# A change to a kernel

A Trainium2 kernel in Tile for eight cores. Each change is traced through the code before it is run; then its result is given, and at the end why.

## The inputs

From the reference program:

~~~python
kernel_name = 'mk_cond_seq_d2_seqx_r2_c563f6'
~~~

The reference program's inputs, by name, type and shape, before any split over the cores:

~~~text
x: bfloat16 [8, 512, 512]
cond_2048: bfloat16 [8, 1024]
mask_BxSx1_fk1: bfloat16 [8, 512, 1]
mask_BxS_ff1: bfloat16 [8, 512]
L0_cond_ln_w: bfloat16 [512]
L0_cond_ln_b: bfloat16 [512]
L0_cond_Wq: bfloat16 [512, 512]
L0_cond_bq: bfloat16 [512]
L0_cond_Wk: bfloat16 [512, 512]
L0_cond_bk: bfloat16 [512]
L0_cond_Wv: bfloat16 [512, 512]
L0_cond_bv: bfloat16 [512]
L0_cond_W_emb: bfloat16 [1024, 1024]
L0_cond_b_emb: bfloat16 [1024]
L0_cond_ln2_w: bfloat16 [512]
L0_cond_ln2_b: bfloat16 [512]
L0_cond_W_out: bfloat16 [512, 512]
L0_cond_b_out: bfloat16 [512]
L1_cond_norm_w: bfloat16 [512]
L1_cond_norm_b: bfloat16 [512]
L1_cond_q_w: bfloat16 [512, 512]
L1_cond_q_b: bfloat16 [512]
L1_cond_k_w: bfloat16 [512, 512]
L1_cond_k_b: bfloat16 [512]
L1_cond_v_w: bfloat16 [512, 512]
L1_cond_v_b: bfloat16 [512]
L1_cond_emb_w: bfloat16 [1024, 1024]
L1_cond_emb_b: bfloat16 [1024]
L1_cond_sb_norm_w: bfloat16 [512]
L1_cond_sb_norm_b: bfloat16 [512]
L1_cond_out_w: bfloat16 [512, 512]
L1_cond_out_b: bfloat16 [512]
~~~

## The kernel

This version passes the check below.

~~~python
from concourse import bass, mybir
from concourse.libnrt import PhysicalAddress, get_dma_mask_from_physical, logical_to_physical_core_id
BF = mybir.dt.bfloat16
F32 = mybir.dt.float32
ALU = mybir.AluOpType
ACTF = mybir.ActivationFunctionType
AX = mybir.AxisListType
P = 128
T = 512
D = 512
NT = 4
EPS = 1e-5
def input_shard_spec():
    b = ("core_a", "core_b", "hbm")
    return {
        "x": (b, None, None),
        "cond_2048": (b, None),
        "mask_BxSx1_fk1": (b, None, None),
        "mask_BxS_ff1": (b, None),
    }
SAFE_LO, SAFE_HI = 1e-30, 1e30
SAFE_SCORE2 = 3600.0
def kernel(tc, ins, outs):
    nc = tc.nc
    out = outs[0]
    V, S, G, PE = nc.vector, nc.scalar, nc.gpsimd, nc.tensor
    branch_engines = [mybir.EngineType.PE, mybir.EngineType.DVE, mybir.EngineType.Activation]
    import contextlib
    with contextlib.ExitStack() as ctx:
        cst = ctx.enter_context(tc.sbuf_pool(name="cst", bufs=1))
        wp = ctx.enter_context(tc.sbuf_pool(name="wp", bufs=1))
        act = ctx.enter_context(tc.sbuf_pool(name="act", bufs=1))
        rot = ctx.enter_context(tc.sbuf_pool(name="rot", bufs=2))
        fbk = ctx.enter_context(tc.sbuf_pool(name="fbk", bufs=1))
        psA = ctx.enter_context(tc.psum_pool(name="psA", bufs=2))
        psB = ctx.enter_context(tc.psum_pool(name="psB", bufs=4))
        def bank(dt=F32):
            if dt == F32:
                return psB.tile([P, 512], F32, name="bk", tag="bk")
            return psB.tile([P, 1024], BF, name="bkh", tag="bk")
        x_sb = act.tile([P, NT, D], BF, name="x_sb")
        xd = ins["x"][0].rearrange("(t p) d -> p t d", p=P)
        for t in range(NT):
            nc.sync.dma_start(out=x_sb[:, t, :], in_=xd[:, t, :])
        where = {}
        def load_rows(rows, names, eng, pos):
            p0 = 0
            for name in names:
                v = ins[name]
                if name == "mask_BxSx1_fk1":
                    v = v[0].rearrange("s o -> (s o)")
                elif len(v.shape) == 2:
                    v = v[0]
                r = v.shape[0] // P
                eng.dma_start(out=rows[p0:p0 + r, :], in_=v.rearrange("(r p) -> r p", p=P))
                where[name] = (pos + p0, r)
                p0 += r
            return p0
        rowsA = cst.tile([16, P], BF, name="rowsA")
        rowsB = cst.tile([64, P], BF, name="rowsB")
        NA = load_rows(rowsA, ["L0_cond_ln_w", "L0_cond_ln_b", "mask_BxSx1_fk1", "L0_cond_bq"], nc.scalar, 0)
        def load_w(name, eng, pieces=2, tag=None):
            w = wp.tile([P, 4, D], BF, name="w_" + name, tag=tag or name)
            src = ins[name].rearrange("(c p) d -> p c d", p=P)
            step = 4 // pieces
            for i in range(pieces):
                eng.dma_start(out=w[:, i * step:(i + 1) * step, :], in_=src[:, i * step:(i + 1) * step, :])
            return w
        def load_bc(ap, name, eng):
            t_ = cst.tile([P, D], BF, name=name)
            eng.dma_start(out=t_[:], in_=ap.to_broadcast([P, D]))
            return t_
        wk0 = load_w("L0_cond_Wk", nc.sync)
        m0bc = load_bc(ins["mask_BxSx1_fk1"].rearrange("o s q -> o (s q)"), "m0bc", nc.sync)
        wv0 = load_w("L0_cond_Wv", nc.sync, 1)
        bv0 = load_bc(ins["L0_cond_bv"].rearrange("(o d) -> o d", o=1), "bv0", nc.sync)
        wq0 = load_w("L0_cond_Wq", nc.sync, 1)
        bo0 = load_bc(ins["L0_cond_b_out"].rearrange("(o d) -> o d", o=1), "bo0", nc.sync)
        m1bc = load_bc(ins["mask_BxS_ff1"][:, :], "m1bc", nc.sync)
        bv1 = load_bc(ins["L1_cond_v_b"].rearrange("(o d) -> o d", o=1), "bv1", nc.sync)
        NB = load_rows(rowsB, ["mask_BxS_ff1", "cond_2048", "L0_cond_ln2_w", "L0_cond_ln2_b", "L0_cond_b_emb",
                               "L1_cond_norm_w", "L1_cond_norm_b", "L1_cond_q_b", "L1_cond_k_b",
                               "L1_cond_sb_norm_w", "L1_cond_sb_norm_b", "L1_cond_emb_b"], nc.sync, NA)
        def load_emb(name, eng):
            w = wp.tile([P, 8, 2 * D], BF, name="we_" + name)
            src = ins[name].rearrange("(c p) d -> p c d", p=P)
            for i in range(4):
                eng.dma_start(out=w[:, 2 * i:2 * i + 2, :], in_=src[:, 2 * i:2 * i + 2, :])
            return w
        we0 = load_emb("L0_cond_W_emb", nc.sync)
        wo0 = load_w("L0_cond_W_out", nc.sync, 1)
        bq0r = cst.tile([1, D], BF, name="bq0r")
        nc.sync.dma_start(out=bq0r[:], in_=ins["L0_cond_bq"].rearrange("(o d) -> o d", o=1))
        we1 = load_emb("L1_cond_emb_w", nc.sync)
        wq1 = load_w("L1_cond_q_w", nc.sync, 1)
        wk1 = load_w("L1_cond_k_w", nc.sync, 1)
        wv1 = load_w("L1_cond_v_w", nc.sync, 1)
        bo1 = load_bc(ins["L1_cond_out_b"].rearrange("(o d) -> o d", o=1), "bo1", nc.sync)
        wo1 = load_w("L1_cond_out_w", nc.sync, 1, "L0_cond_Wk")
        region1 = tc.manual_schedule(engines={mybir.EngineType.PE, mybir.EngineType.Activation, mybir.EngineType.DVE,
                                              mybir.EngineType.Pool})
        ctx1 = contextlib.ExitStack()
        ctx1.enter_context(region1)
        warm = cst.tile([P, D], BF, name="warm")
        V.memset(warm[:], 0.0)
        mhalf = cst.tile([P, NT], F32, name="mhalf")
        V.memset(mhalf[:], -0.5)
        ones1 = cst.tile([1, P], BF, name="ones1")
        V.memset(ones1[:], 1.0)
        onesc = cst.tile([P, 1], BF, name="onesc")
        V.memset(onesc[:], 1.0)
        mean = cst.tile([P, P], BF, name="mean")
        V.memset(mean[:], 1.0 / P)
        tiny = cst.tile([P, 1], F32, name="tiny")
        S.activation(out=tiny[:], in_=mhalf[:, 0:1], func=ACTF.Exp)
        ident = cst.tile([P, P], BF, name="ident")
        G.memset(ident[:], 1.0)
        G.affine_select(out=ident[:], in_=ident[:], compare_op=ALU.is_equal, fill=0.0, base=0,
                        pattern=[[-1, P]], channel_multiplier=1)
        pair = cst.tile([P, 2], BF, name="pair")
        G.memset(pair[:], 0.0)
        for hh in range(2):
            G.memset(pair[64 * hh:64 * hh + 64, hh:hh + 1], 1.0)
        heads = cst.tile([P, 4], BF, name="heads")
        G.memset(heads[:], 0.0)
        for h in range(4):
            G.memset(heads[32 * h:32 * h + 32, h:h + 1], 1.0)
        att_bd = cst.tile([P, 4, P], BF, name="att_bd")
        V.memset(att_bd[:], 0.0)
        def keep_busy(n):
            wps = bank()
            for i in range(n):
                PE.matmul(wps[:], lhsT=warm[:, :P], rhs=warm[:], start=True, stop=True)
        keep_busy(13)
        colA = cst.tile([P, NA], F32, name="colA")
        colB = cst.tile([P, NB], F32, name="colB")
        def columns(rows, n, col):
            colp = bank(BF)
            PE.transpose(colp[:, :n], rows[:n, :], ident[:n, :n])
            S.activation(out=col[:], in_=colp[:, :n], func=ACTF.Copy)
        def cvs(name):
            a, r = where[name]
            return colA[:, a:a + r] if a < NA else colB[:, a - NA:a - NA + r]
        def cv(name, c):
            return cvs(name)[:, c:c + 1]
        class Norm:
            def __init__(self, src, z, tag, zsrc=None, chunks=1):
                self.src, self.z, self.tag, self.chunks = src, z, tag, chunks
                self.zsrc = src if zsrc is None else zsrc
                self.st = rot.tile([P, chunks, 6], F32, name="stt", tag="stt" + tag)
                join(self)
            def moments(self):
                for k in range(self.chunks):
                    self.chunk(k)
            def chunk(self, k):
                w = D // self.chunks
                V.bn_stats(out=self.st[:, k, :], in_=self.src[:, k * w:(k + 1) * w])
            def gathered(self):
                V.bn_aggr(out=self.mv, in_=self.st[:])
            def apply(self, cols=slice(0, D)):
                V.tensor_scalar(out=self.z[:, cols], in0=self.zsrc[:, cols], scalar1=self.mv[:, 0:1], scalar2=self.rs, op0=ALU.subtract, op1=ALU.mult)
        def join(*norms):
            n, tag = len(norms), norms[0].tag
            mv = rot.tile([P, n, 2], F32, name="mv", tag="mv%d" % n + tag)
            rs = rot.tile([P, n], F32, name="rs", tag="rs%d" % n + tag)
            for i, n_ in enumerate(norms):
                n_.all_mv, n_.all_rs = mv, rs
                n_.mv, n_.rs = mv[:, i, :], rs[:, i:i + 1]
        def rstd(norm):
            V.tensor_scalar(out=norm.all_rs[:], in0=norm.all_mv[:, :, 1], scalar1=EPS, scalar2=None, op0=ALU.add)
            G.tensor_tensor(out=norm.all_rs[:], in0=norm.all_rs[:], in1=mhalf[:, :norm.all_rs.shape[1]], op=ALU.pow)
        def stats(*norms):
            join(*norms)
            for f in (Norm.moments, Norm.gathered):
                for n_ in norms:
                    f(n_)
            rstd(norms[0])
        def turned(z, tiles):
            wd = P * len(tiles)
            tps = [bank(BF), bank(BF)]
            for i, t in enumerate(tiles):
                for c in range(4):
                    o = (c % 2) * wd + i * P
                    PE.transpose(tps[c // 2][:, o:o + P], z[:, t, c * P:(c + 1) * P], ident[:])
            return tps
        def transposed(z, w, b, dst, tiles, only_dve=False):
            wd = P * len(tiles)
            n0 = tiles[0] * P
            tps = turned(z, tiles)
            for c in (0, 2, 1, 3):
                src = tps[c // 2][:, (c % 2) * wd:(c % 2 + 1) * wd]
                d = dst[:, c, n0:n0 + wd]
                if c < 2 or only_dve:
                    V.tensor_scalar(out=d, in0=src, scalar1=w(c), scalar2=b(c), op0=ALU.mult, op1=ALU.add)
                else:
                    S.activation(out=d, in_=src, func=ACTF.Identity, scale=w(c), bias=b(c))
        def mask_weight(mbc, name, tag):
            mm = cst.tile([P, 1], F32, name="mm" + tag)
            V.tensor_reduce(out=mm[:], in_=mbc[:], axis=AX.X, op=ALU.max)
            em = cst.tile([P, NT], F32, name="em" + tag)
            V.tensor_scalar(out=em[:], in0=cvs(name), scalar1=mm[:], scalar2=1e6, op0=ALU.subtract, op1=ALU.mult)
            emb = cst.tile([P, NT], BF, name="embb" + tag)
            S.activation(out=emb[:], in_=em[:], func=ACTF.Exp)
            emv = cst.tile([P, NT], F32, name="emv" + tag)
            V.tensor_tensor(out=emv[:], in0=emb[:], in1=cvs(name), op=ALU.mult)
            return mm, emb, emv
        def value_bias(bv, emv, tag):
            bvm = act.tile([P, NT, D], BF, name="bvm" + tag, tag="bvm" + tag)
            for t in range(NT):
                G.tensor_tensor(out=bvm[:, t, :], in0=bv[:], in1=emv[:, t:t + 1].to_broadcast([P, D]), op=ALU.mult)
            return bvm
        def all_true(good, n, total, tag):
            rows = good.shape[0]
            fp = bank()
            PE.matmul(fp[0:1, :n], lhsT=onesc[:rows, :], rhs=good, start=True, stop=True)
            cnt = cst.tile([1, 1], F32, name="cnt" + tag)
            V.tensor_reduce(out=cnt[:], in_=fp[0:1, :n], axis=AX.X, op=ALU.add)
            flag = cst.tile([1, 1], mybir.dt.int32, name="flag" + tag)
            V.tensor_scalar(out=flag[:], in0=cnt[:], scalar1=total - 0.5, scalar2=None, op0=ALU.is_lt)
            return flag
        def unsafe(flag, label, engines=branch_engines):
            return tc.If(nc.values_load(flag[0:1, 0:1], engines=engines, min_val=0, max_val=1), label=label, preferred_fallthrough_block=False)
        def with_bias(src, bo, tag):
            xb = act.tile([P, NT - 1, D], BF, name="xb" + tag, tag="xb")
            for t in range(NT - 1):
                G.tensor_tensor(out=xb[:, t, :], in0=src[:, t, :], in1=bo[:], op=ALU.add)
            return xb
        z0 = act.tile([P, NT, D], BF, name="z0", tag="z")
        xnT = act.tile([P, 4, T], BF, name="xnT", tag="xnT")
        ek = act.tile([P, NT, D], BF, name="ek", tag="e1")
        vv = act.tile([P, NT, D], BF, name="vv", tag="e3")
        eqT = act.tile([P, 4, T], BF, name="eqT", tag="e2")
        sums = cst.tile([P, 36], F32, name="sums")
        rec = cst.tile([P, 36], F32, name="rec")
        y0 = act.tile([P, NT, D], BF, name="y0", tag="e4")
        lnw, lnb = (lambda c: cv("L0_cond_ln_w", c)), (lambda c: cv("L0_cond_ln_b", c))
        def key(t):
            kp = bank()
            for c in range(4):
                PE.matmul(kp[:], lhsT=xnT[:, c, t * P:(t + 1) * P], rhs=wk0[:, c, :], start=(c == 0), stop=(c == 3))
            S.activation(out=ek[:, t, :], in_=kp[:], func=ACTF.Exp)
        def query(j):
            qp = bank()
            for c in range(4):
                PE.matmul(qp[:], lhsT=wq0[:, c, j * P:(j + 1) * P], rhs=xnT[:, c, :], start=(c == 0), stop=(c == 3))
            S.activation(out=eqT[:, j, :], in_=qp[:], func=ACTF.Exp, bias=cv("L0_cond_bq", j))
        def value0(t):
            vp = bank()
            for c in range(4):
                PE.matmul(vp[:], lhsT=xnT[:, c, t * P:(t + 1) * P], rhs=wv0[:, c, :], start=(c == 0), stop=(c == 3))
            V.scalar_tensor_tensor(out=vv[:, t, :], in0=vp[:], scalar=emv0[:, t:t + 1], in1=bvm0[:, t, :], op0=ALU.mult, op1=ALU.add)
        n0 = [Norm(x_sb[:, t, :], z0[:, t, :], "a%d" % t) for t in range(NT)]
        join(n0[0], n0[1])
        join(n0[2], n0[3])
        n0[0].moments()
        n0[1].moments()
        n0[0].gathered()
        n0[1].gathered()
        rstd(n0[0])
        n0[2].moments()
        n0[0].apply()
        n0[1].apply()
        n0[3].moments()
        n0[2].gathered()
        n0[3].gathered()
        rstd(n0[2])
        columns(rowsA, NA, colA)
        transposed(z0, lnw, lnb, xnT, [0, 1])
        n0[2].apply()
        n0[3].apply()
        keep_busy(1)
        key(0)
        transposed(z0, lnw, lnb, xnT, [2, 3])
        mm0, em0, emv0 = mask_weight(m0bc, "mask_BxSx1_fk1", "0")
        bvm0 = value_bias(bv0, emv0, "0")
        key(1)
        key(2)
        key(3)
        value0(0)
        value0(1)
        sp = bank()
        for j in range(4):
            for t in range(NT):
                PE.matmul(sp[:, j:j + 1], lhsT=ek[:, t, j * P:(j + 1) * P], rhs=em0[:, t:t + 1], start=(t == 0), stop=(t == 3))
        V.tensor_copy(out=sums[:, 0:4], in_=sp[:, 0:4])
        V.reciprocal(out=rec[:, 0:4], in_=sums[:, 0:4])
        value0(2)
        value0(3)
        query(0)
        columns(rowsB, NB, colB)
        mm1, em1, emv1 = mask_weight(m1bc, "mask_BxS_ff1", "1")
        bvm1 = value_bias(bv1, emv1, "1")
        sig = cst.tile([P, 8], F32, name="sig")
        S.activation(out=sig[:], in_=cvs("cond_2048"), func=ACTF.Tanh, scale=0.5)
        V.tensor_scalar(out=sig[:], in0=sig[:], scalar1=1.0, scalar2=0.5, op0=ALU.add, op1=ALU.mult)
        silb = cst.tile([P, 8], BF, name="silb")
        V.tensor_tensor(out=silb[:], in0=sig[:], in1=cvs("cond_2048"), op=ALU.mult)
        query(1)
        def mix_k():
            ap_ = bank()
            for j in range(4):
                for t in range(NT):
                    PE.matmul(ap_[:, j * P:(j + 1) * P], lhsT=ek[:, t, j * P:(j + 1) * P], rhs=vv[:, t, j * P:(j + 1) * P],
                              start=(t == 0), stop=(t == 3))
            ap3 = ap_[:].rearrange("p (j l) -> p j l", j=4)
            for hh in range(2):
                sl = slice(64 * hh, 64 * hh + 64)
                V.tensor_tensor(out=att_bd[sl, :, sl], in0=ap3[sl, :, sl],
                                in1=rec[sl, 0:4].unsqueeze(2).to_broadcast([64, 4, 64]), op=ALU.mult)
        def mixed(t):
            yp = bank()
            for j in range(4):
                PE.matmul(yp[:, j * P:(j + 1) * P], lhsT=eqT[:, j, t * P:(t + 1) * P], rhs=att_bd[:, j, :], start=True, stop=True)
            V.tensor_tensor(out=y0[:, t, :].rearrange("p (h d) -> p h d", h=8), in0=yp[:].rearrange("p (h d) -> p h d", h=8),
                            in1=rec[:, 4 + 8 * t:12 + 8 * t].unsqueeze(2).to_broadcast([P, 8, 64]), op=ALU.mult)
        mix_k()
        query(2)
        query(3)
        va = act.tile([P, NT, 16, 33], BF, name="va")
        for t in range(NT):
            G.tensor_copy(out=va[:, t, :, 32:33], in_=em1[:, t:t + 1].unsqueeze(2).to_broadcast([P, 16, 1]))
        keep_busy(2)
        sq_ = bank()
        for j in range(4):
            for t in range(NT):
                o = t * 8 + 2 * j
                PE.matmul(sq_[:, o:o + 2], lhsT=eqT[:, j, t * P:(t + 1) * P], rhs=pair[:], start=True, stop=True)
        V.tensor_copy(out=sums[:, 4:36], in_=sq_[:, 0:32])
        good = cst.tile([P, 36], BF, name="good")
        low = cst.tile([P, 36], BF, name="low")
        V.reciprocal(out=rec[:, 4:36], in_=sums[:, 4:36])
        V.tensor_scalar(out=low[:], in0=sums[:], scalar1=SAFE_LO, scalar2=None, op0=ALU.is_gt)
        V.scalar_tensor_tensor(out=good[:], in0=sums[:], scalar=SAFE_HI, in1=low[:], op0=ALU.is_lt, op1=ALU.mult)
        mixed(0)
        flag0 = all_true(good[:], 36, 36.0 * P, "0")
        mixed(1)
        def condition_half(we, ep, js):
            for j in js:
                for c in range(8):
                    PE.matmul(ep[:, j:j + 1], lhsT=we[:, c, j * P:(j + 1) * P], rhs=silb[:, c:c + 1], start=(c == 0), stop=(c == 7))
        def condition(we, be, tag):
            ep = bank()
            condition_half(we, ep, range(8))
            e = cst.tile([P, 8], F32, name="e" + tag)
            return ep, e, be
        def style_begin(out, t, res, bo, cols):
            PE.matmul(out, lhsT=mean[:], rhs=bo[:, cols], start=True, stop=False)
            PE.matmul(out, lhsT=ident[:], rhs=res[:, t, cols], start=False, stop=False)
        opa = psA.tile([P, 1024], F32, name="opa", tag="st")
        opb = psA.tile([P, 1024], F32, name="opb", tag="st")
        halves = [slice(0, 512), slice(512, 1024)]
        op0 = [(opa, opb)[t // 2][:, halves[t % 2]] for t in range(NT)]
        for t in range(NT):
            style_begin(op0[t], t, x_sb, bo0, slice(0, D))
        with unsafe(flag0, "l0"):
            mb = fbk.tile([1, T], F32, name="mb", tag="f_s")
            V.tensor_scalar(out=mb[:], in0=m0bc[0:1, :], scalar1=mm0[0:1, :], scalar2=1e6, op0=ALU.subtract, op1=ALU.mult)
            mbhi = fbk.tile([1, T], BF, name="mbhi", tag="f_p")
            V.tensor_copy(out=mbhi[:], in_=mb[:])
            mblo = fbk.tile([1, T], BF, name="mblo", tag="f_q")
            V.tensor_tensor(out=mblo[:], in0=mb[:], in1=mbhi[:], op=ALU.subtract)
            fmax = fbk.tile([P, 8], F32, name="fmax", tag="f_max")
            for j in range(4):
                kp = bank()
                for c in range(4):
                    PE.matmul(kp[:], lhsT=wk0[:, c, j * P:(j + 1) * P], rhs=xnT[:, c, :], start=(c == 0), stop=False)
                PE.matmul(kp[:], lhsT=ones1[:], rhs=mbhi[:], start=False, stop=False)
                PE.matmul(kp[:], lhsT=ones1[:], rhs=mblo[:], start=False, stop=True)
                V.tensor_reduce(out=fmax[:, j:j + 1], in_=kp[:], axis=AX.X, op=ALU.max, negate=True)
                fe = fbk.tile([P, T], BF, name="fe", tag="f_e")
                S.activation(out=fe[:], in_=kp[:], func=ACTF.Exp, bias=fmax[:, j:j + 1], accum_out=sums[:, j:j + 1])
                tp = bank(BF)
                for t in range(NT):
                    PE.transpose(tp[:, t * P:(t + 1) * P], fe[:, t * P:(t + 1) * P], ident[:])
                V.tensor_copy(out=ek[:, :, j * P:(j + 1) * P], in_=tp[:, :512].rearrange("p (t d) -> p t d", t=4))
            for t in range(NT):
                qp = bank()
                for c in range(4):
                    PE.matmul(qp[:], lhsT=xnT[:, c, t * P:(t + 1) * P], rhs=wq0[:, c, :], start=(c == 0), stop=False)
                PE.matmul(qp[:], lhsT=ones1[:], rhs=bq0r[:], start=False, stop=True)
                q3 = qp[:].rearrange("p (h d) -> p h d", h=8)
                fm = fbk.tile([P, 8], F32, name="fm", tag="f_max")
                V.tensor_reduce(out=fm[:], in_=q3, axis=AX.X, op=ALU.max)
                fq = fbk.tile([P, D], F32, name="fq", tag="f_q")
                V.tensor_tensor(out=fq[:].rearrange("p (h d) -> p h d", h=8), in0=q3,
                                in1=fm[:].unsqueeze(2).to_broadcast([P, 8, 64]), op=ALU.subtract)
                fe = fbk.tile([P, D], BF, name="feq", tag="f_e")
                S.activation(out=fe[:], in_=fq[:], func=ACTF.Exp)
                V.tensor_reduce(out=sums[:, 4 + 8 * t:12 + 8 * t], in_=fe[:].rearrange("p (h d) -> p h d", h=8), axis=AX.X, op=ALU.add)
                tp = bank(BF)
                for j in range(4):
                    PE.transpose(tp[:, j * P:(j + 1) * P], fe[:, j * P:(j + 1) * P], ident[:])
                V.tensor_copy(out=eqT[:, :, t * P:(t + 1) * P], in_=tp[:, :512].rearrange("p (j n) -> p j n", j=4))
                vp = bank()
                for c in range(4):
                    PE.matmul(vp[:], lhsT=xnT[:, c, t * P:(t + 1) * P], rhs=wv0[:, c, :], start=(c == 0), stop=(c == 3))
                V.tensor_tensor(out=vv[:, t, :], in0=vp[:], in1=bv0[:], op=ALU.add)
                V.tensor_scalar(out=vv[:, t, :], in0=vv[:, t, :], scalar1=cv("mask_BxSx1_fk1", t), scalar2=None, op0=ALU.mult)
            V.reciprocal(out=rec[:], in_=sums[:])
            mix_k()
            mixed(0)
            mixed(1)
        def conditioned(ep_e, lw, lb, tag):
            ep, e, be = ep_e
            V.tensor_tensor(out=e[:], in0=ep[:, :8], in1=cvs(be), op=ALU.add)
            A = cst.tile([P, 4], F32, name="A" + tag)
            B = cst.tile([P, 4], F32, name="B" + tag)
            V.scalar_tensor_tensor(out=A[:], in0=e[:, 0:4], scalar=1.0, in1=cvs(lw), op0=ALU.add, op1=ALU.mult)
            V.scalar_tensor_tensor(out=B[:], in0=e[:, 0:4], scalar=1.0, in1=cvs(lb), op0=ALU.add, op1=ALU.mult)
            V.tensor_tensor(out=B[:], in0=B[:], in1=e[:, 4:8], op=ALU.add)
            return A, B
        class Stylize:
            def __init__(self, y, z, tiles, A, B, wo, res, dst, tag, halves=False):
                self.__dict__.update(y=y, z=z, tiles=tiles, A=A, B=B, wo=wo, res=res, dst=dst, tag=tag, halves=halves)
                self.w = len(tiles) * P
            def stats(self):
                self.nm = [Norm(self.y[:, t, :], self.z[:, t, :], self.tag + str(i)) for i, t in enumerate(self.tiles)]
                stats(*self.nm)
            def apply(self):
                for n_ in self.nm:
                    n_.apply()
            def turn(self):
                w, A, B = self.w, self.A, self.B
                self.sT = rot.tile([P, 4, w], BF, name="sT", tag="sT")
                tps = turned(self.z, self.tiles)
                tp = [tps[c // 2][:, (c % 2) * w:(c % 2 + 1) * w] for c in range(4)]
                if not self.halves:
                    for c in range(2 if w == P else 4):
                        S.activation(out=self.sT[:, c, :], in_=tp[c], func=ACTF.Silu, scale=A[:, c:c + 1], bias=B[:, c:c + 1])
                    if w > P:
                        return
                    u2 = rot.tile([P, 2, w], BF, name="u2", tag="u")
                    for c in range(2):
                        V.tensor_scalar(out=u2[:, c, :], in0=tp[2 + c], scalar1=A[:, 2 + c:3 + c], scalar2=B[:, 2 + c:3 + c], op0=ALU.mult, op1=ALU.add)
                    S.activation(out=self.sT[:, 2:4, :], in_=u2[:], func=ACTF.Silu)
                    return
                self.u = rot.tile([P, 4, w], BF, name="u", tag="u")
                for c in range(4):
                    V.tensor_scalar(out=self.u[:, c, :], in0=tp[c], scalar1=A[:, c:c + 1], scalar2=B[:, c:c + 1], op0=ALU.mult, op1=ALU.add)
            def gate(self):
                th = rot.tile([P, 4, self.w], BF, name="th", tag="th", bufs=1)
                S.activation(out=th[:], in_=self.u[:], func=ACTF.Tanh)
                V.scalar_tensor_tensor(out=self.sT[:], in0=th[:], scalar=1.0, in1=self.u[:], op0=ALU.add, op1=ALU.mult)
            def project(self, i, half):
                t = self.tiles[i]
                if half == 0:
                    self.op = bank()
                for c in (2 * half, 2 * half + 1):
                    PE.matmul(self.op[:], lhsT=self.sT[:, c, i * P:(i + 1) * P], rhs=self.wo[:, c, :], start=(c == 0), stop=(c == 3))
                if half == 1:
                    V.tensor_tensor(out=self.dst(t), in0=self.op[:], in1=self.res(t), op=ALU.add)
            def lay(self):
                self.op = bank()
                style_begin(self.op[:], self.tiles[0], x1, bo1, slice(0, D))
            def cover(self):
                self.finish(self.op[:], 0, slice(0, D))
            def uncover(self):
                S.activation(out=self.dst(self.tiles[0]), in_=self.op[:], func=ACTF.Copy)
            def finish(self, out, i, cols):
                for c in range(4):
                    PE.matmul(out, lhsT=self.sT[:, c, i * P:(i + 1) * P], rhs=self.wo[:, c, cols], start=False, stop=(c == 3))
        parts = {}
        def value(t, half):
            if half == 0:
                parts["v"] = bank()
            vp = parts["v"]
            for c in (2 * half, 2 * half + 1):
                PE.matmul(vp[:], lhsT=xnT1[:, c, t * P:(t + 1) * P], rhs=wv1[:, c, :], start=(c == 0), stop=(c == 3))
            if half == 1:
                V.scalar_tensor_tensor(out=va[:, t, :, 0:32], in0=vp[:].rearrange("p (h d) -> p h d", h=16), scalar=emv1[:, t:t + 1],
                                       in1=bvm1[:, t, :].rearrange("p (h d) -> p h d", h=16), op0=ALU.mult, op1=ALU.add)
        nrm = cst.tile([P, 3], BF, name="nrm")
        sqq = act.tile([P, 4, T], BF, name="sqq", tag="e1")
        sqk = act.tile([P, 4, T], BF, name="sqk", tag="e3")
        half_a, half_b, whole = slice(0, 256), slice(256, 512), slice(0, 512)
        def project_q(j, r, act=False):
            pp = bank()
            w = r.stop - r.start
            for c in range(4):
                PE.matmul(pp[:, :w], lhsT=wq1[:, c, j * P:(j + 1) * P], rhs=xnT1[:, c, r], start=(c == 0), stop=(c == 3))
            if act:
                S.activation(out=qT[:, j, r], in_=pp[:, :w], func=ACTF.Identity, bias=cv("L1_cond_q_b", j))
            else:
                V.tensor_scalar(out=qT[:, j, r], in0=pp[:, :w], scalar1=cv("L1_cond_q_b", j), scalar2=None, op0=ALU.add)
            if r.start:
                for h in range(4):
                    hr = slice(32 * h, 32 * h + 32)
                    V.tensor_copy(out=qM[hr, j, h, :], in_=qT[hr, j, r])
            G.tensor_tensor(out=sqq[:, j, r], in0=qT[:, j, r], in1=qT[:, j, r], op=ALU.mult)
        def project_k(j, r, act=False, cs=(0, 1, 2, 3)):
            if cs[0] == 0:
                parts["k"] = bank()
            pp = parts["k"]
            w = r.stop - r.start
            for c in cs:
                PE.matmul(pp[:, :w], lhsT=wk1[:, c, j * P:(j + 1) * P], rhs=xnT1[:, c, r], start=(c == 0), stop=(c == 3))
            if cs[-1] < 3:
                return
            if act:
                S.activation(out=kT[:, j, r], in_=pp[:, :w], func=ACTF.Identity, bias=cv("L1_cond_k_b", j))
            else:
                V.tensor_scalar(out=kT[:, j, r], in0=pp[:, :w], scalar1=cv("L1_cond_k_b", j), scalar2=None, op0=ALU.add)
            G.tensor_tensor(out=sqk[:, j, r], in0=kT[:, j, r], in1=kT[:, j, r], op=ALU.mult)
        def norms(i):
            np_ = bank()
            ts = (range(NT), range(2), range(2, NT))[i]
            n = 0
            for j in range(4):
                for t in ts:
                    PE.matmul(np_[:, n:n + 4], lhsT=(sqk, sqq, sqq)[i][:, j, t * P:(t + 1) * P], rhs=heads[:], start=True, stop=True)
                    n += 4
            V.tensor_reduce(out=nrm[:, i:i + 1], in_=np_[:, :n], axis=AX.X, op=ALU.max)
        def bound_rows(i):
            bp = bank()
            for o, c in enumerate((0, i)):
                PE.matmul(bp[0:1, o * P:(o + 1) * P], lhsT=nrm[:, c:c + 1], rhs=ident[:], start=True, stop=True)
            nm = cst.tile([1, 2], F32, name="nm%d" % i)
            V.tensor_reduce(out=nm[:], in_=bp[0:1, :2 * P].rearrange("o (i p) -> o i p", i=2), axis=AX.X, op=ALU.max)
            ok = cst.tile([1, 1], F32, name="ok%d" % i)
            V.tensor_scalar(out=ok[:], in0=nm[:, 0:1], scalar1=nm[:, 1:2], scalar2=SAFE_SCORE2, op0=ALU.mult, op1=ALU.is_lt)
            flag = cst.tile([1, 1], mybir.dt.int32, name="flag1%d" % i)
            V.tensor_scalar(out=flag[:], in0=ok[:], scalar1=0.5, scalar2=None, op0=ALU.is_lt)
            flag1.append(flag)
        x1 = act.tile([P, NT, D], BF, name="x1")
        z1 = act.tile([P, NT, D], BF, name="z1", tag="z")
        z2 = act.tile([P, NT, D], BF, name="z2", tag="z2")
        xnT1 = act.tile([P, 4, T], BF, name="xnT1", tag="xnT")
        kT = act.tile([P, 4, T], BF, name="kT", tag="e2")
        qM = act.tile([P, 4, 4, 256], BF, name="qM")
        for j in range(4):
            G.memset(qM[:, j, :, :], 0.0)
        qT = act.tile([P, 4, T], BF, name="qT")
        Ah1 = cst.tile([P, 4], F32, name="Ah1")
        Bh1 = cst.tile([P, 4], F32, name="Bh1")
        full1 = []
        def style_weights(e1):
            A1, B1 = conditioned(e1, "L1_cond_sb_norm_w", "L1_cond_sb_norm_b", "1")
            V.tensor_scalar(out=Ah1[:], in0=A1[:], scalar1=0.5, scalar2=None, op0=ALU.mult)
            V.tensor_scalar(out=Bh1[:], in0=B1[:], scalar1=0.5, scalar2=None, op0=ALU.mult)
            full1.extend((A1, B1))
        n1 = [Norm(y0[:, t, :], z1[:, t, :], "b%d" % t) for t in range(NT)]
        sa = Stylize(y0, z1, [0, 1], None, None, wo0, None, None, "b")
        sb = Stylize(y0, z1, [2, 3], None, None, wo0, None, None, "b")
        full = slice(0, D)
        n2 = [Norm(op0[t], z2[:, t, :], "c%d" % t, zsrc=None if t < 2 else x1[:, t, :]) for t in range(NT)]
        S.activation(out=tiny[:], in_=rec[:, 0:1], func=ACTF.Silu)
        stats(n1[0], n1[1])
        mixed(2)
        n1[0].apply()
        n1[1].apply()
        e0 = condition(we0, "L0_cond_b_emb", "0")
        A0, B0 = conditioned(e0, "L0_cond_ln2_w", "L0_cond_ln2_b", "0")
        sa.A = sb.A = A0
        sa.B = sb.B = B0
        mixed(3)
        keep_busy(1)
        sa.turn()
        keep_busy(4)
        stats(n1[2], n1[3])
        n1[2].apply()
        n1[3].apply()
        sa.finish(op0[0], 0, full)
        sa.finish(op0[1], 1, full)
        sb.turn()
        e1 = bank(), cst.tile([P, 8], F32, name="e1"), "L1_cond_emb_b"
        condition_half(we1, e1[0], range(3))
        stats(n2[0], n2[1])
        S.activation(out=tiny[:], in_=sb.sT[:, 3, 0:1], func=ACTF.Exp)
        n2[0].apply()
        n2[1].apply()
        for t in (0, 1):
            S.activation(out=x1[:, t, :], in_=op0[t], func=ACTF.Copy)
        sb.finish(op0[2], 0, full)
        sb.finish(op0[3], 1, full)
        lnw1, lnb1 = (lambda c: cv("L1_cond_norm_w", c)), (lambda c: cv("L1_cond_norm_b", c))
        transposed(z2, lnw1, lnb1, xnT1, [0, 1])
        condition_half(we1, e1[0], range(3, 8))
        stats(n2[2], n2[3])
        style_weights(e1)
        project_k(0, half_a, True)
        project_q(0, half_a, True)
        for t in (2, 3):
            S.activation(out=x1[:, t, :], in_=op0[t], func=ACTF.Copy)
        project_k(1, half_a, True)
        n2[2].apply()
        n2[3].apply()
        project_q(1, half_a)
        ctx1.close()
        y1 = act.tile([P, NT, D], BF, name="y1", tag="z2")
        z3 = act.tile([P, NT, D], BF, name="z3", tag="z")
        o_sb = act.tile([P, NT, D], BF, name="o_sb", tag="e4")
        recvs = [act.tile([P, 7, D], BF, name="recv%d" % t) for t in range(NT)]
        def attention_true_max(tiles):
            mb = fbk.tile([P, T], F32, name="mb1", tag="f_q")
            V.tensor_scalar(out=mb[:], in0=m1bc[:], scalar1=mm1[:], scalar2=1e6, op0=ALU.subtract, op1=ALU.mult)
            fv = act.tile([P, NT, D], BF, name="fv", tag="e3")
            mcol = cvs("mask_BxS_ff1")
            xt = xnT1[:].rearrange("p c (t n) -> p c t n", t=NT)
            hf = fbk.tile([P, 4], F32, name="hf", tag="f_h")
            V.tensor_copy(out=hf[:], in_=heads[:])
            def one(ap):
                return ap.rearrange("p o n -> p (o n)")
            with tc.For_i(0, NT, 1) as t:
                vp = bank()
                for c in range(4):
                    PE.matmul(vp[:], lhsT=one(xt[:, c, bass.ds(t, 1), :]), rhs=wv1[:, c, :], start=(c == 0), stop=(c == 3))
                V.tensor_tensor(out=vp[:], in0=vp[:], in1=bv1[:], op=ALU.add)
                V.tensor_scalar(out=one(fv[:, bass.ds(t, 1), :]), in0=vp[:], scalar1=mcol[:, bass.ds(t, 1)], scalar2=None, op0=ALU.mult)
            with tc.For_i(0, 4, 1) as g:
                kg = one(kT[:, bass.ds(g, 1), :])
                with tc.For_i(0, 4, 1) as h:
                    for t in tiles:
                        sp_ = bank()
                        qg = fbk.tile([P, P], BF, name="qg", tag="f_g")
                        V.tensor_scalar(out=qg[:], in0=one(qT[:, bass.ds(g, 1), t * P:(t + 1) * P]), scalar1=hf[:, bass.ds(h, 1)],
                                        scalar2=None, op0=ALU.mult)
                        PE.matmul(sp_[:], lhsT=qg[:], rhs=kg, start=True, stop=True)
                        fs = fbk.tile([P, T], F32, name="fs", tag="f_s")
                        V.tensor_tensor(out=fs[:], in0=sp_[:], in1=mb[:], op=ALU.add)
                        fm = fbk.tile([P, 2], F32, name="fm1", tag="f_max")
                        V.tensor_reduce(out=fm[:, 0:1], in_=fs[:], axis=AX.X, op=ALU.max, negate=True)
                        fe = fbk.tile([P, T], BF, name="fe1", tag="f_e")
                        S.activation(out=fe[:], in_=fs[:], func=ACTF.Exp, bias=fm[:, 0:1], accum_out=fm[:, 1:2])
                        tp = bank(BF)
                        for m in range(NT):
                            PE.transpose(tp[:, m * P:(m + 1) * P], fe[:, m * P:(m + 1) * P], ident[:])
                        fp = fbk.tile([P, T], BF, name="fp1", tag="f_p")
                        V.tensor_copy(out=fp[:], in_=tp[:, :512])
                        yp = bank()
                        def heads_of(ap):
                            ap = ap.rearrange("p (g h d) -> p g h d", g=4, h=4)[:, bass.ds(g, 1), bass.ds(h, 1), :]
                            return ap.rearrange("p o u d -> p (o u d)")
                        for m in range(NT):
                            PE.matmul(yp[:, 0:32], lhsT=fp[:, m * P:(m + 1) * P], rhs=heads_of(fv[:, m, :]), start=(m == 0), stop=(m == 3))
                        V.reciprocal(out=fm[:, 0:1], in_=fm[:, 1:2])
                        V.tensor_scalar(out=heads_of(y1[:, t, :]), in0=yp[:, 0:32], scalar1=fm[:, 0:1], scalar2=None, op0=ALU.mult)
        od = out.rearrange("b (t p) d -> p b t d", p=P)
        blocks = [[0, 1], [2], [3]]
        last = len(blocks) - 1
        nlast = Norm(y1[:, 3, :], z3[:, 3, :], "e", chunks=4)
        NARROW = ((1, 0), (1, 1), (2, 1), (2, 2))
        class Group:
            def __init__(self, bi, g):
                self.bi, self.g, self.tiles = bi, g, blocks[bi]
                self.n = len(self.tiles)
                self.pt = None
                self.narrow = (bi, g) in NARROW
            def alloc(self):
                if self.pt is None:
                    self.pt = rot.tile([P, 4, 4, self.n * P], BF, name="pt", tag="pt", bufs=3)
            def weights(self, m, h, i):
                return self.pt[:, h, m, i * P:(i + 1) * P] if self.n == 2 or self.narrow else self.pt[:, m, h, :]
            def values(self, h):
                if h == 0:
                    if (self.bi, self.g) == (last, 3):
                        hold = psA.tile([P, 1024], F32, name="hold", tag="st")
                        self.yp = hold[:, :132].rearrange("p (i h d) -> p i h d", i=1, h=4)
                    else:
                        self.yp = psB.tile([P, self.n, 4, 33], F32, name="yp", tag="bk")
                for i in range(self.n):
                    for m in range(4):
                        mm = PE.matmul(self.yp[:, i, h, :], lhsT=self.weights(m, h, i), rhs=va[:, m, self.g * 4 + h, :],
                                  start=(m == 0), stop=(m == 3))
                if h == 3 and (self.bi, self.g) != (last, 3):
                    self.normalize()
            def normalize(self):
                    rc = rot.tile([P, self.n, 4, 1], F32, name="rc", tag="rc")
                    V.reciprocal(out=rc[:], in_=self.yp[:, :, :, 32:33])
                    for i, t in enumerate(self.tiles):
                        V.tensor_tensor(out=y1[:, t, self.g * P:(self.g + 1) * P].rearrange("p (h d) -> p h d", h=4), in0=self.yp[:, i, :, 0:32],
                                        in1=rc[:, i, :, :].to_broadcast([P, 4, 32]), op=ALU.mult)
                    if self.bi == last:
                        nlast.chunk(self.g)
        class Step:
            def __init__(self, grp, k):
                self.grp, self.k = grp, k
            def scores(self):
                g = self.grp.g
                self.st = psA.tile([P, 1024], F32, name="st", tag="st")
                if self.grp.n == 2:
                    for i in range(2):
                        m = self.k // 2 * 2 + i
                        for o in range(2):
                            h = 2 * (self.k % 2) + o
                            hr = slice(32 * h, 32 * h + 32)
                            PE.matmul(self.st[:, 512 * o + 256 * i:512 * o + 256 * i + 256], lhsT=kT[hr, g, m * P:(m + 1) * P],
                                      rhs=qT[hr, g, 0:256], start=True, stop=True)
                elif self.grp.narrow:
                    n0 = self.grp.tiles[0] * P
                    for m in range(4):
                        for o in range(2):
                            h = 2 * self.k + o
                            hr = slice(32 * h, 32 * h + 32)
                            PE.matmul(self.st[:, 512 * o + P * m:512 * o + P * m + P], lhsT=kT[hr, g, m * P:(m + 1) * P],
                                      rhs=qT[hr, g, n0:n0 + P], start=True, stop=True)
                else:
                    n0 = self.grp.tiles[0] * P - 256
                    for i in range(2):
                        m = 2 * self.k + i
                        PE.matmul(self.st[:, 512 * i:512 * i + 512].rearrange("p (h n) -> p h n", h=4), lhsT=kT[:, g, m * P:(m + 1) * P],
                                  rhs=qM[:, g, :, n0:n0 + P], start=True, stop=True)
            def exp(self):
                self.grp.alloc()
                if self.grp.n == 2:
                    h, m = 2 * (self.k % 2), self.k // 2 * 2
                    out_ = self.grp.pt[:, h:h + 2, m:m + 2, :].rearrange("p h m n -> p h (m n)")
                    in__ = self.st[:].rearrange("p (h c) -> p h c", h=2)
                else:
                    out_ = self.grp.pt[:, 2 * self.k:2 * self.k + 2, :, :].rearrange("p m h n -> p (m h n)")
                    in__ = self.st[:]
                S.activation(out=out_, in_=in__, func=ACTF.Exp)
        groups = [[Group(bi, g) for g in range(4)] for bi in range(len(blocks))]
        order = [(0, g, k) for ks in ((0, 1), (2, 3)) for g in (0, 1) for k in ks]
        for bi in range(len(blocks)):
            for g in range(4):
                order += [(bi, g, k) for k in range(2 * len(blocks[bi])) if (bi, g, k) not in order]
        steps = [Step(groups[bi][g], k) for bi, g, k in order]
        done_at = {(bi, g): i for i, (bi, g, k) in enumerate(order)}
        NS = len(steps)
        fill = {k: [] for k in range(NS + 8)}
        flag1, xb1 = [], []
        def at(k, f, *args):
            fill[k].append((f, args))
        def values_all(grp):
            for h in range(4):
                grp.values(h)
        def branch(bi):
            with unsafe(flag1[min(bi, 1)], "l1_%d" % bi, mybir.ALL_ENGINES):
                attention_true_max(blocks[bi])
                if bi == last:
                    for k in range(3):
                        nlast.chunk(k)
                    gl = groups[last][3]
                    V.tensor_copy(out=gl.yp[:, 0, :, 0:32], in_=y1[:, 3, 3 * P:4 * P].rearrange("p (h d) -> p h d", h=4))
                    V.memset(gl.yp[:, 0, :, 32:33], 1.0)
        sty = [Stylize(y1, z3, tiles, full1[0] if bi == last else Ah1, full1[1] if bi == last else Bh1, wo1,
                       lambda t: xb1[0][:, t, :], lambda t: o_sb[:, t, :], "d%d" % bi, halves=bi < last)
               for bi, tiles in enumerate(blocks)]
        arrivals = [slice(1, 4, 2), slice(5, 8, 2), slice(2, 5, 2), slice(6, 7)]
        with tc.collective(replica_groups=[list(range(8))], shared_outs=[r[:] for r in recvs], sems=NT + len(arrivals) - 1) as cc:
            def gather(t):
                recv = recvs[t]
                groups_ = [list(range(8))[r] for r in arrivals] if t == NT - 1 else [list(range(1, 8))]
                for arm in tc.SwitchCoreId([mybir.EngineType.Pool, mybir.EngineType.SP]):
                    rank = arm.logical % 8
                    root = logical_to_physical_core_id(arm.logical - rank, arm.node_id_4, trn_type="TRN2")
                    if rank == 0:
                        masks = {r: get_dma_mask_from_physical(
                            logical_to_physical_core_id(arm.logical + r, arm.node_id_4, trn_type="TRN2"), root) for r in range(1, 8)}
                        if t == 0:
                            cc.wait_entry_barrier(synchronizes=[r[:] for r in recvs])
                        nc.sync.dma_start(out=od[:, 0, t, :], in_=o_sb[:, t, :])
                        for k, ranks in enumerate(groups_):
                            a, b, st = ranks[0], ranks[-1] + 1, ranks[-1] - ranks[0] if t == NT - 1 and len(ranks) > 1 else 1
                            cc.wait_inc(cc.sems[t + k], sum(bin(masks[r]).count("1") for r in ranks),
                                        acquire=[recv[:, r - 1, :] for r in ranks])
                            nc.sync.dma_start(out=od[:, a:b:st, t, :], in_=recv[:, a - 1:b - 1:st, :])
                    else:
                        pa = PhysicalAddress.from_phys(root)
                        mask = get_dma_mask_from_physical(arm.pa.phys, root)
                        cc.remote_dma(recv[:, rank - 1, :], o_sb[:, t, :], remote_sem=cc.sems[t + next(k for k, g in enumerate(groups_) if rank in g)], pid=pa.pnc,
                                      routing_id=pa.rid, dma_engine_mask=mask)
            lo, hi = (0, 1), (2, 3)
            at(0, value, 0, 0)
            at(0, value, 0, 1)
            at(1, project_k, 0, half_b)
            at(1, value, 1, 0)
            at(2, value, 1, 1)
            at(3, project_k, 1, half_b)
            at(4, project_k, 2, whole, False, lo)
            at(4, project_k, 2, whole, False, hi)
            at(5, project_q, 2, half_a)
            at(5, value, 2, 0)
            at(6, value, 2, 1)
            at(6, project_k, 3, whole, False, lo)
            at(7, project_k, 3, whole, False, hi)
            at(7, value, 3, 0)
            at(8, value, 3, 1)
            at(8, project_q, 3, half_a)
            for j, k in enumerate((12, 13, 15, 17)):
                at(k, project_q, j, half_b)
            at(10, norms, 0)
            at(11, norms, 1)
            at(12, bound_rows, 1)
            at(21, norms, 2)
            at(22, bound_rows, 2)
            at(10, lambda: xb1.append(with_bias(x1, bo1, "1")))
            for gs in groups:
                for grp in gs:
                    k = done_at[(grp.bi, grp.g)]
                    for h in range(4):
                        if grp.n == 2 and grp.g < 2:
                            at((9, 10 + h // 2)[grp.g], grp.values, h)
                        elif grp.n == 2 and grp.g == 2:
                            at(12 + h // 2, grp.values, h)
                        elif (grp.bi, grp.g) == (last, 3):
                            at(k, grp.values, h)
                        else:
                            at(k - (1 if grp.n == 2 else 0) + h // 2, grp.values, h)
            for bi in range(last):
                k = done_at[(bi, 3)] + (1 if len(blocks[bi]) == 2 else 2)
                fill[k][:0] = [(branch, (bi,)), (sty[bi].stats, ())]
                at(k + 1, sty[bi].apply)
                if len(blocks[bi]) == 2:
                    at(k + 4, sty[bi].turn)
                    at(k + 7, sty[bi].gate)
                    at(k + 8, sty[bi].project, 0, 0)
                    at(k + 8, sty[bi].project, 0, 1)
                    at(k + 8, gather, 0)
                    at(k + 10, sty[bi].project, 1, 0)
                    at(k + 11, sty[bi].project, 1, 1)
                    at(k + 11, gather, 1)
                else:
                    at(k + 2, sty[bi].turn)
                    at(k + 4, sty[bi].gate)
                    at(k + 4, sty[bi].lay)
                    at(k + 5, sty[bi].cover)
                    at(k + 6, sty[bi].uncover)
                    at(k + 6, gather, 2)
            with tc.manual_schedule(engines={mybir.EngineType.PE, mybir.EngineType.Activation, mybir.EngineType.DVE, mybir.EngineType.Pool}):
                steps[0].scores()
                steps[1].scores()
                transposed(z2, lnw1, lnb1, xnT1, [2, 3], True)
                spare = (18, 19, 20, 21, 22, 23, 28, 29)
                for k in range(NS):
                    steps[k].exp()
                    if k in spare:
                        keep_busy(1)
                    if k + 2 < NS:
                        steps[k + 2].scores()
                    for f, args in fill[k]:
                        f(*args)
                for k in range(NS, NS + 8):
                    for f, args in fill[k]:
                        f(*args)
                branch(last)
                groups[last][3].normalize()
                S.activation(out=tiny[:], in_=groups[last][3].pt[:, 3, 3, 0:1], func=ACTF.Silu)
                nlast.gathered()
                rstd(nlast)
                cols = [slice(0, 256), slice(256, 512)]
                ops = [bank() for _ in cols]
                for op, cl in zip(ops, cols):
                    style_begin(op[:, :256], 3, x1, bo1, cl)
                keep_busy(4)
                for cl in cols:
                    nlast.apply(cl)
                sty[last].turn()
                for c in range(4):
                    for op, cl in zip(ops, cols):
                        PE.matmul(op[:, :256], lhsT=sty[last].sT[:, c, :], rhs=wo1[:, c, cl], start=False, stop=(c == 3))
                V.tensor_copy(out=o_sb[:, 3, cols[0]], in_=ops[0][:, :256])
                S.activation(out=o_sb[:, 3, cols[1]], in_=ops[1][:, :256], func=ACTF.Copy)
                gather(3)
~~~

## The check

Each version is built for the chip and then run in the instruction-level simulator with its race detector on. The run must end, and the outputs must be finite and agree with the reference within bounds. A version can fail by a data race, a semaphore race, a deadlock, NaN or inf, wrong values, a read of memory that it has not written, or a refusal by the build. The simulator fills memory that was never written with NaN and refuses most reads of bytes that still belong to an earlier tile. Tile gives a tile its slot at its first write; tiles of one tag take their slots in the order in which the code first writes them, while other ready work may be reordered; a deadlock over slots is found when the kernel is built.

## Change 1, to the kernel above

~~~diff
--- before.py
+++ after.py
@@ -469,6 +469,7 @@
             if half == 1:
                 V.scalar_tensor_tensor(out=va[:, t, :, 0:32], in0=vp[:].rearrange("p (h d) -> p h d", h=16), scalar=emv1[:, t:t + 1],
                                        in1=bvm1[:, t, :].rearrange("p (h d) -> p h d", h=16), op0=ALU.mult, op1=ALU.add)
+        NARROW = ((1, 0), (1, 1), (2, 1), (2, 2))
         nrm = cst.tile([P, 3], BF, name="nrm")
         sqq = act.tile([P, 4, T], BF, name="sqq", tag="e1")
         sqk = act.tile([P, 4, T], BF, name="sqk", tag="e3")
@@ -482,10 +483,12 @@
                 S.activation(out=qT[:, j, r], in_=pp[:, :w], func=ACTF.Identity, bias=cv("L1_cond_q_b", j))
             else:
                 V.tensor_scalar(out=qT[:, j, r], in0=pp[:, :w], scalar1=cv("L1_cond_q_b", j), scalar2=None, op0=ALU.add)
-            if r.start:
+            wide = [t for t in (2, 3) if (t - 1, j) not in NARROW]
+            if r.start and wide:
+                a, b = wide[0] * P, wide[-1] * P + P
                 for h in range(4):
                     hr = slice(32 * h, 32 * h + 32)
-                    V.tensor_copy(out=qM[hr, j, h, :], in_=qT[hr, j, r])
+                    V.tensor_copy(out=qM[hr, j, h, a - 256:b - 256], in_=qT[hr, j, a:b])
             G.tensor_tensor(out=sqq[:, j, r], in0=qT[:, j, r], in1=qT[:, j, r], op=ALU.mult)
         def project_k(j, r, act=False, cs=(0, 1, 2, 3)):
             if cs[0] == 0:
@@ -638,7 +641,6 @@
         blocks = [[0, 1], [2], [3]]
         last = len(blocks) - 1
         nlast = Norm(y1[:, 3, :], z3[:, 3, :], "e", chunks=4)
-        NARROW = ((1, 0), (1, 1), (2, 1), (2, 2))
         class Group:
             def __init__(self, bi, g):
                 self.bi, self.g, self.tiles = bi, g, blocks[bi]
@@ -777,7 +779,7 @@
             at(7, value, 3, 0)
             at(8, value, 3, 1)
             at(8, project_q, 3, half_a)
-            for j, k in enumerate((12, 13, 15, 17)):
+            for j, k in enumerate((12, 13, 15, 18)):
                 at(k, project_q, j, half_b)
             at(10, norms, 0)
             at(11, norms, 1)
@@ -799,20 +801,20 @@
                             at(k - (1 if grp.n == 2 else 0) + h // 2, grp.values, h)
             for bi in range(last):
                 k = done_at[(bi, 3)] + (1 if len(blocks[bi]) == 2 else 2)
-                fill[k][:0] = [(branch, (bi,)), (sty[bi].stats, ())]
+                n = 2 * bi
+                fill[k][n:n] = [(branch, (bi,)), (sty[bi].stats, ())]
                 at(k + 1, sty[bi].apply)
                 if len(blocks[bi]) == 2:
                     at(k + 4, sty[bi].turn)
                     at(k + 7, sty[bi].gate)
-                    at(k + 8, sty[bi].project, 0, 0)
-                    at(k + 8, sty[bi].project, 0, 1)
-                    at(k + 8, gather, 0)
+                    fill[k + 9][:0] = [(sty[bi].project, (0, 0)), (sty[bi].project, (0, 1))]
+                    at(k + 9, gather, 0)
                     at(k + 10, sty[bi].project, 1, 0)
                     at(k + 11, sty[bi].project, 1, 1)
                     at(k + 11, gather, 1)
                 else:
                     at(k + 2, sty[bi].turn)
-                    at(k + 4, sty[bi].gate)
+                    at(k + 5, sty[bi].gate)
                     at(k + 4, sty[bi].lay)
                     at(k + 5, sty[bi].cover)
                     at(k + 6, sty[bi].uncover)
@@ -824,10 +826,10 @@
                 spare = (18, 19, 20, 21, 22, 23, 28, 29)
                 for k in range(NS):
                     steps[k].exp()
+                    if k + 2 < NS:
+                        steps[k + 2].scores()
                     if k in spare:
                         keep_busy(1)
-                    if k + 2 < NS:
-                        steps[k + 2].scores()
                     for f, args in fill[k]:
                         f(*args)
                 for k in range(NS, NS + 8):
~~~

### Trace

1. The diff, hunk by hunk.
 - `NARROW` moves up to just before `nrm`; the value is the same.
 - `project_q`: the copy into `qM` is limited to the columns of tiles whose (block, j) is not in `NARROW`.
 - The old `NARROW` line is removed.
 - `project_q(3, half_b)` moves from slot 17 to slot 18.
 - `fill[k][:0]` becomes `fill[k][n:n]` with n = 2·bi; block 0's projection of tile 0 and `gather(0)` move from k+8 to k+9, the projection put at the front of the list; block 1's `gate` moves from k+4 to k+5.
 - `keep_busy(1)` now follows `steps[k + 2].scores()`.

2. Name check. `NARROW` is read in `project_q`, first called in region 1 as `project_q(0, half_a, True)`. The new definition stands before that call, and `Group.__init__` reads the same local later. Closed.

3. The `qM` columns. `wide = [t for t in (2, 3) if (t - 1, j) not in NARROW]`; block 1 is tile 2 and block 2 is tile 3.
 - j=0: (1,0) is in, (2,0) is not, so wide=[3], a=384, b=512, `qM` columns 128:256.
 - j=1: (1,1) and (2,1) are both in, so wide is empty.
 - j=2: (1,2) is not in, (2,2) is, so wide=[2], a=256, b=384, columns 0:128.
 - j=3: both are wide, a=256, b=512, columns 0:256.
 Shapes: in and out are both [32, 128] or [32, 256], on the same partitions `hr`. Readers: `Step.scores` reads `qM[:, g, :, n0:n0 + P]` only for n==1 and not narrow, with n0 = 0 for tile 2 and 128 for tile 3. These are (1,2), (1,3), (2,0), (2,3), and each read column is among those copied. The off-diagonal zeros come from `G.memset(qM[:, j, :, :], 0.0)`, unchanged. Narrow groups read `qT`. With r = half_a, `r.start` is 0 and nothing is copied, as before. Closed.

4. The order list, needed for the slots. Initial part: (0,0,0),(0,0,1),(0,1,0),(0,1,1),(0,0,2),(0,0,3),(0,1,2),(0,1,3) at 0..7. Then (0,2,0..3) at 8..11 and (0,3,0..3) at 12..15. Block 1: g0 at 16,17; g1 at 18,19; g2 at 20,21; g3 at 22,23. Block 2: g0 at 24,25; g1 at 26,27; g2 at 28,29; g3 at 30,31. NS=32, and `fill` has keys 0..39.

5. Does `project_q(3, half_b)` at slot 18 come before its readers in program order? The scores of step k+2 are issued in iteration k before the fills of k. Step 22 is the first g=3 step of block 1, issued at k=20, after the fill of 18. Block 2 g3 comes later. `sqq[:, 3, 256:512]` is read by `norms(2)` at 21, also after 18. The branch for block 1 reads `qT` later still. Closed by slot 18 < 20.

6. Branch positions. Block 0: k = done_at[(0,3)] + 1 = 16, n=0, so `fill[16][:0]` gets branch(0) and stats as before. Block 1: k = 23 + 2 = 25, n=2: `fill[25][2:2]`. What stands in `fill[25]` at that moment? Values are added first: group (1,3), k=23, h//2 gives 23 and 24. Group (2,0), k=25: h=0,1 at 25 and h=2,3 at 26. So `fill[25]` starts with values(0), values(1) of (2,0). Block 0 entries: k+1=17 apply, 20 turn, 23 gate, 25 project(0,0) and project(0,1) by `fill[25][:0]`, gather(0) appended at 25, 26 project(1,0), 27 project(1,1) and gather(1). So before bi=1: [project(0,0), project(0,1), values 0, values 1, gather(0)]. Inserting at 2 gives [project, project, branch(1), stats(1), values 0, values 1, gather(0)].

7. Does branch(1) land between accumulations? `project(0, 1)` closes its group with c=3 and adds into `o_sb[:, 0, :]`, so that bank is released before the `If`. values(0) of (2,0) begins after the branch, as before. The bank `self.yp` of (1,3) was normalized in slot 24, so the `y1` that `attention_true_max([2])` overwrites is complete, and sty[1].stats follows the branch. Closed.

8. Flag for branch(1): `flag1[1]` is appended by `bound_rows(2)` at 22; 22 < 25. branch(0) at 16 uses flag1[0] from slot 12. Within branch(0), is qT for j=3 half_b, now produced at slot 18, needed? It handles tiles 0 and 1, reading columns `t * P` below 256. kT is complete by slot 7. The `fv` tile takes tag e3, which is `sqk`; its last read is `norms(0)` at 10. `sqq` has tag e1 and is untouched by the branch. Closed.

9. Was `project_q(3, half_b)` formerly at 17, after the branch at 16 too? Yes, so its side of the branch does not change.

10. Block 0 style chain. `gate` at 23 writes `sT`, `project` at 25 reads it. `sT` comes from `rot` with two buffers, tag "sT". sty[1].turn at k+2=27 writes the next. Order within `fill[27]`: values entries of (2,1) come first (27 and 28), then block 0's project(1,1) and gather(1), then sty[1].turn. project(1,1) reads sty[0].sT before turn; two slots exist anyway (sa, sb used earlier). Tag "u" holds sty[0].u, then sty[1].u; gate reads each. `th` is single-buffered: sty[0] at 23, sty[1] at 30. Closed.

11. Is the `self.op` bank held too long? sty[0].project(1,0) at 26 allocates a `bk` bank, released after 27's second half. Just before it, values of (2,0) h=2,3 finish another yp begun at 25; in between, values of (2,1) begin at 27. `bk` has four slots, so at most about three are live. In block 1, lay is at 29 and cover at 30, with uncover at 31.

12. sty[1].gate at slot 30 against cover at slot 30. The appends are `at(k+5, gate)`, then `at(k+4, lay)`, then `at(k+5, cover)`. So `fill[30]` has gate before cover. cover reads `sT`, filled by gate on all four chunks. Program order writes before the read, and Tile derives the semaphore. `lay` at 29 opens an accumulation with start=True in its own bank; between lay and cover, `keep_busy(1)` at 29 is issued before the fill, and values of (2,2) use another tile. Live `bk` at 30: the style bank, yp of (2,2) (29 and 30), the (2,3) yp being in psA. Within four. Closed.

13. (last,3) values: `at(31, ...)` allocates `hold` from psA tag "st" after step 31's scores were issued at k=29. `hold` is first written in fill 31, after `steps[31].exp()`. Two slots: hold takes step 30's. Unchanged by the diff.

14. `keep_busy` after scores: at k=18, the `wps` bank is taken from `bk` after the scores' PE writes. Its tile has no reader. The previous bank owner in rotation has its consumer issued earlier; at 18, `bk` holds yp of at most one open group plus `wps`. `keep_busy` writes a start=True matmul only to its own bank, so no open accumulation loses bits; the Trainium skill's PSUM page says that `first_mm` clears only the bank written. At k=28 or 29, open banks are: yp of (2,1) finished at 28, and, opened in the fill of 29, yp of (2,2) and the style bank of `lay`. Does a slot wait cycle arise? A PE wait would be for an Activation or DVE read already issued earlier in their orders: no cycle.

15. gather(0) at slot 25 now follows branch(1). It waits on sems[0] and uses SP and Pool queues; it reads `o_sb[:, 0, :]` written by project(0,1) earlier in the same slot. Its receivers and increments match per t: seven senders, index t + k. gather(0) still precedes gather(1) at 27 and gather(2) at 31, so `wait_entry_barrier` at t==0 stays first. The branch uses `mybir.ALL_ENGINES`, but no remote wait stands inside it, and all cores run both in the same order whether the branch is taken or not. Does the taken branch of block 1 touch `o_sb`? It writes `y1[:, 2, :]` only. Closed.

16. xb1 is used by project(0): appended at slot 10, tag "xb". `res(0)` reads tile 0. Closed.

17. Weighing. The riskiest new access is the narrowed `qM` copy against the wide scores reads, closed by the column match in step 3; next is the split of `fill[25]`, closed by step 6's list, in which both projection halves precede the branch. No fault was found; a pass is expected, with residual doubt over slot interplay around the moved branch.

Verdict before the run: it passes the check (chance of passing: 90 in 100).

### Result

The version passed the check.

## Why change 1 passed

A near version deadlocked:

~~~text
concourse.bass_interp.DeadlockException: Deadlock detected!
Tile bk_1863 (needed by I-1845, BassTileConditionalBlock from kernel.py::730) is waiting for a slot of tag 'bk' (without tag= or offset=, a tile's tag is its name) of pool 'psB' (bufs=4); only 1 of that tag's slots is held (by bk_1818), but this control-flow block can't start until as many are free as its body uses.
If the tiles on a line above must be live at the same time, raise bufs= for their tag or give some of them another tag.
Core 0, ins I-1923, InstBNStats from kernel.py::157 deadlocked waiting for instruction I-1917, InstTensorScalarPtr from kernel.py::639 to complete in instruction I-1923
[cut]
~~~

From that version to this one:

~~~diff
--- before.py
+++ after.py
@@ -802,11 +802,11 @@
             for bi in range(last):
                 k = done_at[(bi, 3)] + (1 if len(blocks[bi]) == 2 else 2)
-                fill[k][:0] = [(branch, (bi,)), (sty[bi].stats, ())]
+                n = 2 * bi
+                fill[k][n:n] = [(branch, (bi,)), (sty[bi].stats, ())]
                 at(k + 1, sty[bi].apply)
                 if len(blocks[bi]) == 2:
                     at(k + 4, sty[bi].turn)
                     at(k + 7, sty[bi].gate)
-                    at(k + 8, sty[bi].project, 0, 0)
-                    at(k + 9, sty[bi].project, 0, 1)
+                    fill[k + 9][:0] = [(sty[bi].project, (0, 0)), (sty[bi].project, (0, 1))]
                     at(k + 9, gather, 0)
                     at(k + 10, sty[bi].project, 1, 0)
~~~

The place most likely to break is slot 25, where `branch(1)` meets block 0's projection of tile 0. `project(0, 0)` takes `self.op = bank()`, and only the `V.tensor_tensor` at the end of `project(0, 1)` frees it.

In this version `fill[k + 9][:0]` puts both halves at the head of `fill[25]`. `fill[k][n:n]` with n = 2 then places the branch and `stats` behind them. The values of (1,3) were normalized in slot 24, and those of (2,0) start after the branch.

The near version opened the bank in slot 24 and appended `project(0, 1)` to slot 25, while `fill[k][:0]` put the branch ahead of it. The block waited for a `bk` slot with one held by bk_1818, which is that `self.op`: every other bank opened before the block has its last reader before it too. The releasing add stood behind the block in the manual order, so neither could proceed.

The deciding rule comes from the message: the block "can't start until as many are free as its body uses". The body needs all four, since three free slots of four were not enough: its attention takes `vp`, `sp_`, `tp` and `yp`. The build found the cycle, so no program existed. In the starting kernel both halves stood in slot 24, before the branch.

On a chip. No chip run of this version is shown, and a pass in the simulator leaves that open.

The trace in hindsight. Steps 6 and 7 decided it: the recounted list of `fill[25]` puts both projection halves before the branch. Step 7 did not name the rule that the block needs free slots for its body; the near run supplies it.

Step 15 is false twice. "It waits on sems[0]": `cc.wait_inc` there only declares the count, and on rank 0 alone; the later DMA that reads `recv` does the waiting. "It writes `y1[:, 2, :]` only": the taken branch also writes `fv`, `mb`, `hf` and its scratch tiles; `o_sb` is indeed untouched.

Step 10 is false in saying that `sty[1].turn` at 27 writes the next `sT`: with `halves` set, `turn` writes `u` and not `sT`, and `gate` writes `sT` at slot 30. Step 11's "at most about three" holds: up to `project(1, 1)` at most two banks are open, and in slot 27 the two that `sty[1].turn` takes stand beside the `yp` of (2,1). The pass settles the doubt over slot interplay around the moved branch, since a deadlock over slots is found when the kernel is built.

To carry over. When work is moved around a conditional block under a manual schedule, check that the tiles which the body does not itself use, opened before the block and released only after it, leave the body as many slots of each tag as it needs.
